# Filler matmuls on the tensor engine during the start-up phase, to hold its clock up

A Trainium2 kernel in raw Bass, reviewed for correctness before it was run.

## The reference

~~~python
import numpy as np
import jax
import jax.numpy as jnp
def _softmax(x, axis=-1):
    return jax.nn.softmax(x, axis=axis)
def _gelu(x):
    return jax.nn.gelu(x, approximate=True)
def _silu(x):
    return jax.nn.silu(x)
def _sigmoid(x):
    return jax.nn.sigmoid(x)
def _layernorm(x, axis=-1, eps=1e-05):
    m = jnp.mean(x, axis=axis, keepdims=True)
    v = jnp.var(x, axis=axis, keepdims=True)
    return (x - m) / jnp.sqrt(v + eps)
def _scatter_add(tgt, idx, src, axis=0):
    return tgt.at[idx].add(src)
def _segment_sum(src, seg, n):
    return jax.ops.segment_sum(src, seg, n)
kernel_name = 'mk_seq_preln_d1_jaxref_r8_2ebc8a'
def setup_inputs(seed: int=0):
    np.random.seed(seed)
    _w = jnp.asarray
    def _L0_attn_setup():
        import jax, jax.numpy as jnp
        import numpy as np
        HIDDEN = 256
        N_HEADS = 16
        HEAD_DIM = HIDDEN // N_HEADS
        def rotate_half(x):
            x1, x2 = jnp.split(x, 2, axis=-1)
            return jnp.concatenate([-x2, x1], axis=-1)
        key = jax.random.key(seed)
        k0, k1, k2, k3, k4 = jax.random.split(key, 5)
        B, S = (1, 256)
        scale = 1.0 / np.sqrt(HIDDEN)
        return {'hidden_states': jax.random.normal(k0, (B, S, HIDDEN), dtype=jnp.float32), 'Wq': jax.random.normal(k1, (HIDDEN, HIDDEN), dtype=jnp.float32) * scale, 'Wk': jax.random.normal(k2, (HIDDEN, HIDDEN), dtype=jnp.float32) * scale, 'Wv': jax.random.normal(k3, (HIDDEN, HIDDEN), dtype=jnp.float32) * scale, 'Wo': jax.random.normal(k4, (HIDDEN, HIDDEN), dtype=jnp.float32) * scale, 'gate': jnp.zeros((1, N_HEADS, 1, 1), dtype=jnp.float32)}
    _L0_attn_in = _L0_attn_setup()
    def _L0_ffn_setup():
        import jax, jax.numpy as jnp
        import numpy as np
        B, S, D, H = (4, 256, 256, 1024)
        def fwht(x):
            orig_shape = x.shape
            n = orig_shape[-1]
            x = x.reshape(-1, n)
            h = 1
            while h < n:
                xb = x.reshape(-1, n // (2 * h), 2, h)
                a = xb[:, :, 0, :]
                b = xb[:, :, 1, :]
                x = jnp.stack([a + b, a - b], axis=2).reshape(-1, n)
                h *= 2
            scale = jnp.asarray(1.0 / np.sqrt(n), dtype=x.dtype)
            return (x * scale).reshape(orig_shape)
        key = jax.random.key(seed)
        kx, k1, k2, k3 = jax.random.split(key, 4)
        x = jax.random.normal(kx, (B, S, D), dtype=jnp.float32)
        W1 = jax.random.normal(k1, (H, D), dtype=jnp.float32) * (1.0 / np.sqrt(D))
        W2 = jax.random.normal(k2, (D, H), dtype=jnp.float32) * (1.0 / np.sqrt(H))
        W3 = jax.random.normal(k3, (H, D), dtype=jnp.float32) * (1.0 / np.sqrt(D))
        return {'x': x, 'W1': W1, 'W2': W2, 'W3': W3}
    _L0_ffn_in = _L0_ffn_setup()
    _d = {'L0_attn_hidden_states': _L0_attn_in['hidden_states'], 'L0_attn_Wq': _L0_attn_in['Wq'], 'L0_attn_Wk': _L0_attn_in['Wk'], 'L0_attn_Wv': _L0_attn_in['Wv'], 'L0_attn_Wo': _L0_attn_in['Wo'], 'L0_attn_gate': _L0_attn_in['gate'], 'L0_ffn_W1': _L0_ffn_in['W1'], 'L0_ffn_W2': _L0_ffn_in['W2'], 'L0_ffn_W3': _L0_ffn_in['W3']}
    _x0 = _d['L0_attn_hidden_states']
    _d['L0_attn_hidden_states'] = jax.random.normal(jax.random.fold_in(jax.random.key(seed), 1), (4, 256, 256), dtype=_x0.dtype)
    del _x0
    return _d
def reference(L0_attn_hidden_states, L0_attn_Wq, L0_attn_Wk, L0_attn_Wv, L0_attn_Wo, L0_attn_gate, L0_ffn_W1, L0_ffn_W2, L0_ffn_W3):
    def _L0_attn_ref(hidden_states, Wq, Wk, Wv, Wo, gate):
        import jax, jax.numpy as jnp
        import numpy as np
        HIDDEN = 256
        N_HEADS = 16
        HEAD_DIM = HIDDEN // N_HEADS
        def rotate_half(x):
            x1, x2 = jnp.split(x, 2, axis=-1)
            return jnp.concatenate([-x2, x1], axis=-1)
        B, S, H = hidden_states.shape
        q = hidden_states @ Wq.T
        k = hidden_states @ Wk.T
        v = hidden_states @ Wv.T
        inv_freq = 1.0 / 10000.0 ** (jnp.arange(0, H, 2, dtype=jnp.float32) / H)
        t = jnp.arange(S, dtype=jnp.float32)
        freqs = t[:, None] * inv_freq[None, :]
        emb = jnp.concatenate([freqs, freqs], axis=-1)[None]
        cos, sin = (jnp.cos(emb), jnp.sin(emb))
        q = q * cos + rotate_half(q) * sin
        k = k * cos + rotate_half(k) * sin
        def split_heads(x):
            return x.reshape(B, S, N_HEADS, HEAD_DIM).transpose(0, 2, 1, 3)
        q, k, v = (split_heads(q), split_heads(k), split_heads(v))
        k_feat = jax.nn.elu(k) + 1.0
        memory = jnp.einsum('bhsd,bhse->bhde', k_feat, v)
        norm_term = k_feat.sum(axis=2)
        q_feat = jax.nn.elu(q) + 1.0
        mem_out = jnp.einsum('bhsd,bhde->bhse', q_feat, memory)
        denom = jnp.einsum('bhsd,bhd->bhs', q_feat, norm_term)[..., None]
        mem_out = mem_out / denom
        scale = 1.0 / jnp.sqrt(jnp.float32(HEAD_DIM))
        scores = jnp.einsum('bhqd,bhkd->bhqk', q, k) * scale
        attn = jnp.einsum('bhqk,bhkd->bhqd', jax.nn.softmax(scores, axis=-1), v)
        g = jax.nn.sigmoid(gate)
        combined = g * mem_out + (1.0 - g) * attn
        combined = combined.transpose(0, 2, 1, 3).reshape(B, S, H)
        return combined @ Wo.T
    def _L0_ffn_ref(x, W1, W2, W3):
        import jax, jax.numpy as jnp
        import numpy as np
        B, S, D, H = (4, 256, 256, 1024)
        def fwht(x):
            orig_shape = x.shape
            n = orig_shape[-1]
            x = x.reshape(-1, n)
            h = 1
            while h < n:
                xb = x.reshape(-1, n // (2 * h), 2, h)
                a = xb[:, :, 0, :]
                b = xb[:, :, 1, :]
                x = jnp.stack([a + b, a - b], axis=2).reshape(-1, n)
                h *= 2
            scale = jnp.asarray(1.0 / np.sqrt(n), dtype=x.dtype)
            return (x * scale).reshape(orig_shape)
        up_gate = jnp.einsum('bsd,hd->bsh', x, W1)
        up_lin = jnp.einsum('bsd,hd->bsh', x, W3)
        hidden = jax.nn.silu(up_gate) * up_lin
        hidden = fwht(hidden)
        out = jnp.einsum('bsh,dh->bsd', hidden, W2)
        return out
    x = L0_attn_hidden_states
    x = x + _L0_attn_ref(_layernorm(x, axis=-1), L0_attn_Wq, L0_attn_Wk, L0_attn_Wv, L0_attn_Wo, L0_attn_gate)
    x = x + _L0_ffn_ref(_layernorm(x, axis=-1), L0_ffn_W1, L0_ffn_W2, L0_ffn_W3)
    return x
_drawn_inputs = setup_inputs
def setup_inputs(seed=0):
    import zlib
    import numpy as np
    out = dict(_drawn_inputs(seed))
    spreads = {'L0_attn_gate': (0.0, 2.0)}
    factors = {}
    for name, (base, spread) in spreads.items():
        noise = np.random.default_rng([zlib.crc32(name.encode()), seed]).standard_normal(out[name].shape)
        drawn = base * np.exp(spread * noise) if base else spread * noise
        out[name] = jnp.asarray(drawn.astype(out[name].dtype))
    for name, factor in factors.items():
        out[name] = (out[name] * factor).astype(out[name].dtype)
    return out
~~~

## The kernel before

This version passed the check below.

Parts that the change does not touch are left out, as marked.

~~~python
from contextlib import ExitStack
import numpy as np
import concourse.bass as bass
from concourse import mybir
F32 = mybir.dt.float32
F32R = mybir.dt.float32r
ALU = mybir.AluOpType
ACT = mybir.ActivationFunctionType
AX = mybir.AxisListType
P = 128
NB, S, D = 4, 256, 256
NH, HD = 16, 16
FF = 1024
TT = S // P
DC = D // P
FC = FF // P
NG = NH // 4
HH = NH // DC
STRIP = 32
VW = HD + 1
ROW_STEP = 8
ROW_AT = (0, 4, 5)
MAXROW = 2
EPS = 1e-5
SCALE = HD ** -0.5
C_ID, C_HAD, C_COS, C_SIN, C_MASK = 0, P, 2 * P, 2 * P + S, 2 * P + 2 * S
NCONST = C_MASK + HH
# ... lines 28 to 43 left out
def build(nc, x, wqT, wkT, wvT, woT, gate, w1T, w3T, w2T, const, out):
    with ExitStack() as ctx:
        def sb(name, shape, dt=F32):
            return ctx.enter_context(nc.sbuf_tensor(name, shape, dt))
        def sem(name):
            return ctx.enter_context(nc.semaphore(name))
        def bank(name):
            return ctx.enter_context(nc.psum_tensor(name, [P, 2, 256], F32))
        score_bank = [bank("score_bank0"), bank("score_bank1")]
        exp_bank = [bank("exp_bank0"), bank("exp_bank1")]
        pv_bank = bank("pv_bank")
        misc_bank = [bank("misc_bank0"), bank("misc_bank1")]
# ... lines 56 to 99 left out
        k_stack = sb("k_stack", [P, NH, S], F32R)
        v_strips = [sb("v_strips0", [P, TT, NH, STRIP]), sb("v_strips1", [P, TT, NH, STRIP])]
        kfT = sb("kfT", [P, TT, D])
        mem = sb("mem", [P, DC, HH, STRIP])
# ... lines 104 to 121 left out
        w13_in = [sem("w1_in"), sem("w3_in")]
        (const_in, w2_in, wo_in, gate_in, pad_zero, mhalf_set, wo_zero, stack_zero, zeros_set, v_const, mem_zero, wqkv_hi_s, wqkv_lo_s, w13_hi_s, w1_lo_s, w3_lo_s,
         had_ps, had_sb, fly, w2_hi_s, w2_lo_s, gate_exp, gate_s) = [sem(n) for n in (
             "const_in w2_in wo_in gate_in pad_zero mhalf_set wo_zero stack_zero zeros_set v_const mem_zero wqkv_hi_s wqkv_lo_s w13_hi_s w1_lo_s w3_lo_s "
             "had_ps had_sb fly w2_hi_s w2_lo_s gate_exp gate_s").split()]
        (ln_stats, ln_mv, ln_ve, ln_rstd, ln_xn, hT_ps, hT_hi_s, hT_lo_s, h2T_ps, h2T_hi_s, h2T_lo_s) = [
# ... lines 128 to 140 left out
        ROUNDS = range(-1, NB + 1)
        def hT_bank(b):
            return pv_bank if b == 1 else misc_bank[0]
        def head_bank(b, c):
            return exp_bank[c] if b == 1 else qk_bank[c]
        def chunk(b, c):
            return FC * b + c if 0 <= b < NB else None
        def chunk_bank(n):
            return (exp_bank if n % FC in (7, 0, 1, 2) else score_bank)[n % 2]
        def stack_count(b):
            return 16 * (6 + 7 * b)
        def has(b):
            return 0 <= b < NB
        PIECES = (slice(0, 2), slice(2, 3), slice(3, 4))
        NP = len(PIECES)
        LN_ORDER = []
# ... lines 157 to 162 left out
        LN = {key: n for n, key in enumerate(LN_ORDER)}
# ... lines 164 to 236 left out
        def _(act):
# ... lines 238 to 255 left out
            def evac_v(b):
                act.wait_ge(v_ps, b + 1)
                if b < 2:
                    act.wait_ge(v_const, 4)
                else:
                    act.wait_ge(pv_group, NG * (b - 1))
                act.activation(v_strips[b % 2][:, :, :, 0:HD],
                               v_bank[b][:].rearrange("p t (h e) -> p t h e", e=HD), ACT.Copy).then_inc(v_sb, 1)
            def exp_elu(b):
# ... lines 265 to 286 left out
            def exp_head(b, h):
# ... lines 288 to 290 left out
                if NH * b + h == 0:
                    act.wait_ge(had_ps, 4)
                act.activation(prob[:, h % 8], exp_bank[h % 2][:], ACT.Exp, scale=SCALE).then_inc(prob_s, 1)
            def evac_att(b, u):
                gs = PIECES[u]
# ... lines 296 to 484 left out
        def _(dve):
            def zeros_and_ones():
                for k in range(2):
                    dve.memset(v_strips[k][:], 0.0).then_inc(v_const, 1)
                dve.memset(mem[:], 0.0).then_inc(mem_zero, 1)
                dve.memset(rowmax_pad[:, NH * TT:], 0.0).then_inc(pad_zero, 1)
                dve.wait_ge(v_const, 2)
                for k in range(2):
                    dve.memset(v_strips[k][:, :, :, HD:VW], 1.0).then_inc(v_const, 1)
            def ln_statistics(n):
                which, b = LN_ORDER[n]
# ... lines 496 to 708 left out
                if r == 0:
                    butterfly(dve, 2)
                ffn_gate(chunk(r - 1, 6))
                if has(r):
                    combine(r, 0)
                if has(r + 1):
                    row_maxima(r + 1, (0,))
                if has(r):
                    combine(r, 1)
                if has(r + 1):
                    row_maxima(r + 1, (1,))
                    memory_strips(r + 1)
            ffn_gate(chunk(NB - 1, 7))
            second_residual(NB - 1)
        @block.tensor
        def _(pe):
            free = {}
            def claim(bank):
                if bank.name in free:
                    pe.wait_ge(*free[bank.name])
                return bank
            def three(out_ap, lhs, rhs, start, stop, **kw):
                pe.matmul(out_ap, lhs[0], rhs[0], start=start, stop=False, **kw)
                pe.matmul(out_ap, lhs[0], rhs[1], start=False, stop=False, **kw)
                return pe.matmul(out_ap, lhs[1], rhs[0], start=False, stop=stop, **kw)
            def transpose_rows(n):
                which, b = LN_ORDER[n]
                done, reader = ((hT_ps, hT_lo_s), (h2T_ps, h2T_lo_s))[which - 1]
                if n == 0:
                    pe.wait_ge(const_in, 16)
                pe.wait_ge(ln_xn, TT * (n + 1))
                bank = claim(hT_bank(b) if which == 1 else pv_bank)
                for c in range(DC):
                    for tt in range(TT):
                        mm = pe.transpose(bank[:, c, tt * P:tt * P + P], xn[:, tt, c * P:c * P + P], ident)
                mm.then_inc(done, 1)
                free[bank.name] = (reader, b + 1)
            def project_qk(b, part):
                if part == 0:
                    pe.wait_ge(hT_hi_s, b + 1)
                    pe.wait_ge(hT_lo_s, b + 1)
                if part < 2 and b == 0:
                    pe.wait_ge(wqkv_hi_s, part + 1)
                    pe.wait_ge(wqkv_lo_s, part + 1)
                c, m = divmod(part, 2)
                bank = claim(head_bank(b, c)) if m == 0 else head_bank(b, c)
                cols = slice(c * P, c * P + P)
                for k in range(DC):
                    mm = three(bank[:, m, :], (wqkv_hi[:, m, k, cols], wqkv_lo[:, m, k, cols]),
                               (hT_hi[:, k, :], hT_lo[:, k, :]), k == 0, k == DC - 1)
                if m == 1:
                    mm.then_inc(qk_ps, 1)
                free[bank.name] = (rope_prod, 4 * (b + 1))
            def project_v(b, tt):
                if b == 0:
                    pe.wait_ge(wqkv_hi_s, 3)
                    pe.wait_ge(wqkv_lo_s, 3)
                bank = claim(v_bank[b]) if tt == 0 else v_bank[b]
                rows = slice(tt * P, tt * P + P)
                for k in range(DC):
                    mm = three(bank[:, tt, :], (hT_hi[:, k, rows], hT_lo[:, k, rows]),
                               (wqkv_hi[:, 2, k, :], wqkv_lo[:, 2, k, :]), k == 0, k == DC - 1)
                if tt == TT - 1:
                    mm.then_inc(v_ps, 1)
                free[bank.name] = (v_sb, b + 1)
            def scores(b, heads):
                for h in heads:
                    if h % HH == 0:
                        pe.wait_ge(stack_in[h // HH], stack_count(b))
                    bank = claim(score_bank[h % 2])
                    for tt in range(TT):
                        mm = pe.matmul(bank[:, tt, :], q_stack[:, h, tt * P:tt * P + P], k_stack[:, h, :],
                                       start=True, stop=True)
                    mm.then_inc(score_ps, 1)
                    free[bank.name] = (rowmax_s, NH * b + h + 1)
            def transpose_max(b):
                pe.wait_ge(rowmax_s, NH * (b + 1))
                if b == 0:
                    pe.wait_ge(pad_zero, 1)
                bank = claim(pv_bank)
                pe.transpose(bank[:, 0, 0:P], rowmax_pad[:], ident).then_inc(maxT_ps, 1)
                free[bank.name] = (nm_lo_s, b + 1)
            def shifted_scores(b, h):
                if h == 0:
                    pe.wait_ge(maxrow_in, 32 * (b + 1))
                bank = claim(exp_bank[h % 2])
                for tt in range(TT):
                    mm = pe.matmul(bank[:, tt, :], k_stack[:, h, tt * P:tt * P + P], q_stack[:, h, :],
                                   start=True, stop=True)
                mm.then_inc(exp_ps, 1)
                free[bank.name] = (prob_s, NH * b + h + 1)
            def product_v(b, g, tt):
                if g == 0 and tt == 0:
                    pe.wait_ge(v_sb, b + 1)
                bank, half = (pv_bank, g % 2) if g < 3 else (misc_bank[1], 0)
                if tt == 0:
                    pe.wait_ge(prob_s, NH * b + 4 * g + 4)
                    if g != 1:
                        claim(bank)
                for j in range(4):
                    h = 4 * g + j
                    mm = pe.matmul(bank[STRIP * j:STRIP * j + STRIP, half, :], v_strips[b % 2][:, tt, h, :],
                                   prob[:, h % 8, tt, :], start=(tt == 0), stop=(tt == TT - 1))
                if tt == TT - 1:
                    mm.then_inc(pv_group, 1)
                free[bank.name] = (att_sb, NP * b + (1, 1, 2, 3)[g])
            def transpose_features(b):
                pe.wait_ge(feat_s, b + 1)
                bank = claim(misc_bank[0])
                for tt in range(TT):
                    for c in range(DC):
                        mm = pe.transpose(bank[:, tt, c * P:c * P + P], feat[:, c, 1, tt * P:tt * P + P], ident)
                mm.then_inc(kfT_ps, 1)
                free[bank.name] = (kfT_sb, b + 1)
            def memory(b):
                pe.wait_ge(kfT_sb, b + 1)
                pe.wait_ge(v_sb, b + 1)
                bank = claim(misc_bank[0])
                for c in range(DC):
                    for tt in range(TT):
                        mm = pe.matmul(bank[:, c, 0:HH * VW], kfT[:, tt, c * P:c * P + P],
                                       v_strips[b % 2][:, tt, HH * c:HH * c + HH, 0:VW],
                                       start=(tt == 0), stop=(tt == TT - 1))
                mm.then_inc(mem_ps, 1)
                free[bank.name] = (mem_sb, 2 * (b + 1))
            def read_memory(b, c):
                pe.wait_ge(mem_sb, 2 * (b + 1))
                bank = claim(misc_bank[c])
                for u in range(2):
                    mm = pe.matmul(bank[:, u, :], mem[:, c, 4 * u:4 * u + 4, :].rearrange("p h e -> p (h e)"),
                                   feat[:, c, 0, :], start=True, stop=True)
                mm.then_inc(lin_ps, 1)
                free[bank.name] = (lin_sb, 2 * b + c + 1)
            def residual_in(b):
                bank = claim(pv_bank)
                for tt in range(TT):
                    pe.matmul(bank[:, tt, :], ident, xs[:, b, tt, :], start=(tt == 0), stop=False, skip_group_check=True)
            def project_out(b, g):
                if g == 0 and b == 0:
                    pe.wait_ge(wo_in, 64)
                pe.wait_ge(comb_s, NP * b + (1, 1, 2, 3)[g])
                bank = pv_bank
                for tt in range(TT):
                    mm = pe.matmul(bank[:, tt, :], att[:, g, tt * P:tt * P + P], wo[:, g, :],
                                   start=False, stop=(g == NG - 1), skip_group_check=True)
                if g == NG - 1:
                    mm.then_inc(wo_ps, 1)
                free[bank.name] = (x2_s, b + 1)
            def ffn_up(n, m):
                if n is None:
                    return
                b, c = divmod(n, FC)
                if m == 0 and c == 0:
                    if b == 0:
                        pe.wait_ge(w13_hi_s, 2)
                        pe.wait_ge(w1_lo_s, 4)
                        pe.wait_ge(w3_lo_s, 4)
                    pe.wait_ge(h2T_hi_s, b + 1)
                bank = claim(chunk_bank(n)) if m == 0 else chunk_bank(n)
                cols = slice(c * P, c * P + P)
                for k in range(DC):
                    for w in (w13_hi, w13_lo):
                        pe.matmul(bank[:, m, :], w[:, m, k, cols], h2T_hi[:, k, :], start=(k == 0 and w is w13_hi), stop=False)
                if m == 0 and c == 0:
                    pe.wait_ge(h2T_lo_s, b + 1)
                for k in range(DC):
                    mm = pe.matmul(bank[:, m, :], w13_hi[:, m, k, cols], h2T_lo[:, k, :], start=False, stop=(k == DC - 1))
                if m == 1:
                    mm.then_inc(up_ps, 1)
                free[bank.name] = (hid_s, n + 1)
            def ffn_down(n):
                if n is None:
                    return
                b, c = divmod(n, FC)
                if n == 0:
                    pe.wait_ge(w2_hi_s, 1)
                    pe.wait_ge(w2_lo_s, 1)
                pe.wait_ge(hid_hi_s, n + 1)
                bank = claim(down_bank) if c == 0 else down_bank
                for tt in range(TT):
                    for w in (w2_hi, w2_lo):
                        pe.matmul(bank[:, tt, :], hid_hi[:, n % 3, tt * P:tt * P + P], w[:, c, :],
                                  start=(c == 0 and tt == 0 and w is w2_hi), stop=False, skip_group_check=True)
                pe.wait_ge(hid_lo_s, n + 1)
                for tt in range(TT):
                    mm = pe.matmul(bank[:, tt, :], hid_lo[:, n % 3, tt * P:tt * P + P], w2_hi[:, c, :],
                                   start=False, stop=(c == FC - 1), skip_group_check=True)
                mm.then_inc(down_ps, 1)
                free[bank.name] = (y_s, TT * (b + 1))
            def hadamard(u):
                if u == 0:
                    pe.wait_ge(w2_in, 16)
                bank = claim(had_bank[u % 2])
                for k in range(2):
                    mm = pe.matmul(bank[:, k, :], had, w2_in_raw[:, 2 * u + k, :], start=True, stop=True)
                mm.then_inc(had_ps, 1)
                free[bank.name] = (had_sb, u + 1)
            UP_AT = ((),) * 10 + ((0,), (1,), (2,), (3,), (4,), (5,))
            UP_IN_EXP = {0: (4, 0), 1: (4, 1), 3: (5, 0), 4: (5, 1), 8: (6, 0), 11: (6, 1)}
            DOWN_IN_EXP = {2: 2, 7: 3, 12: 4}
            transpose_rows(0)
            for part in range(4):
                project_qk(0, part)
            transpose_rows(1)
            for tt in range(TT):
                project_v(0, tt)
            for part in range(4):
                project_qk(1, part)
            scores(0, (0, 1))
            for tt in range(TT):
                project_v(1, tt)
            for r in range(0, NB + 1):
                for h in range(NH):
                    if has(r) and h >= 2:
                        scores(r, (h,))
                    if h < 4 and r >= 1 and has(r + 1):
                        project_qk(r + 1, h)
                    if h >= 12 and r == 0:
                        hadamard(h - 12)
                    if h == 6 and r == 0:
                        transpose_features(0)
                    if h == 8 and r == 0:
                        memory(0)
                    if h == 0 and has(r - 1):
                        residual_in(r - 1)
                    if 1 <= h < 5 and has(r - 1):
                        project_out(r - 1, h - 1)
                    if h in (9, 10) and r >= 1 and has(r + 1):
                        project_v(r + 1, h - 9)
                    if h == 8 and has(r - 1):
                        transpose_rows(LN[(2, r - 1)])
                    if h in (6, 7):
                        ffn_up(chunk(r - 2, 7), h - 6)
                    if h == 10:
                        ffn_down(chunk(r - 2, 7))
                    for i in UP_AT[h]:
                        ffn_up(chunk(r - 1, i // 2), i % 2)
                if has(r):
                    transpose_max(r)
                    read_memory(r, 0)
                    read_memory(r, 1)
                for m in range(2):
                    ffn_up(chunk(r - 1, 3), m)
                ffn_down(chunk(r - 1, 0))
                ffn_down(chunk(r - 1, 1))
                for h in range(NH):
                    if has(r):
                        shifted_scores(r, h)
                    if h in UP_IN_EXP:
                        c, m = UP_IN_EXP[h]
                        ffn_up(chunk(r - 1, c), m)
                    if has(r) and h >= 5 and h % 4 in (1, 2):
                        product_v(r, h // 4 - 1, h % 4 - 1)
                    if h == 7 and has(r + 2):
                        transpose_rows(LN[(1, r + 2)])
                    if h in DOWN_IN_EXP:
                        ffn_down(chunk(r - 1, DOWN_IN_EXP[h]))
                if r == NB:
                    for m in range(2):
                        ffn_up(chunk(r - 1, 7), m)
                if has(r + 1):
                    transpose_features(r + 1)
                ffn_down(chunk(r - 1, 5))
                if has(r + 1):
                    scores(r + 1, (0, 1))
                if has(r):
                    for tt in range(TT):
                        product_v(r, NG - 1, tt)
                if has(r + 1):
                    memory(r + 1)
                ffn_down(chunk(r - 1, 6))
            ffn_down(chunk(NB - 1, 7))
def kernel(L0_attn_hidden_states, L0_attn_Wq, L0_attn_Wk, L0_attn_Wv, L0_attn_Wo, L0_attn_gate,
           L0_ffn_W1, L0_ffn_W2, L0_ffn_W3):
    import concourse.bacc as bacc
    from concourse.bass_utils import run_bass_kernel_spmd
    def turned(w):
        return np.ascontiguousarray(np.asarray(w).T)
    def by_dim(w):
        return np.ascontiguousarray(np.asarray(w).T.reshape(D, DC, HH, HD).transpose(0, 1, 3, 2).reshape(D, D))
    gates = np.ascontiguousarray(np.repeat(np.asarray(L0_attn_gate).reshape(NG, 4).T, STRIP, axis=0))
    arrays = {
        "x": np.ascontiguousarray(L0_attn_hidden_states),
        "wqT": by_dim(L0_attn_Wq), "wkT": by_dim(L0_attn_Wk), "wvT": turned(L0_attn_Wv), "woT": turned(L0_attn_Wo),
        "gate": gates,
        "w1T": turned(L0_ffn_W1), "w3T": turned(L0_ffn_W3), "w2T": turned(L0_ffn_W2),
        "const": shape_constants(),
    }
    nc = bacc.Bacc("TRN2", target_bir_lowering=False, num_devices=1)
    aps = [nc.dram_tensor(f"in_{n}", a.shape, F32, kind="ExternalInput").ap() for n, a in arrays.items()]
    out = nc.dram_tensor("out_y", (NB, S, D), F32, kind="ExternalOutput").ap()
    build(nc, *aps, out)
    r = run_bass_kernel_spmd(nc, [{f"in_{n}": a for n, a in arrays.items()}], core_ids=[0])
    return r.results[0]["out_y"]
~~~

## The change

The tensor engine's clock is halved when it has been idle and rises only after a few microseconds of sustained work. The change issues filler matmuls in the kernel's opening: three before the first transposes, two before the first query/key projection and four after the first value projection, where the engine would otherwise wait for the normalisation and the hi/lo splits. They read the constant-filled `v_strips[0]` once `v_const` reaches 4, and write `exp_bank[0]`, which is not yet in use. `project_qk(1, ...)` later overwrites that bank with `start=True`, so the filler results are never read.

~~~diff
--- before.py
+++ after.py
@@ -905,14 +905,22 @@
                 free[bank.name] = (had_sb, u + 1)
             UP_AT = ((),) * 10 + ((0,), (1,), (2,), (3,), (4,), (5,))
             UP_IN_EXP = {0: (4, 0), 1: (4, 1), 3: (5, 0), 4: (5, 1), 8: (6, 0), 11: (6, 1)}
             DOWN_IN_EXP = {2: 2, 7: 3, 12: 4}
+            def keep_clock(count):
+                for _ in range(count):
+                    pe.matmul(exp_bank[0][:], v_strips[0][:, 0, 0:4, :].rearrange("p h e -> p (h e)"),
+                              v_strips[0][:, 0, :, :].rearrange("p h e -> p (h e)"), start=True, stop=True)
+            pe.wait_ge(v_const, 4)
+            keep_clock(3)
             transpose_rows(0)
+            keep_clock(2)
             for part in range(4):
                 project_qk(0, part)
             transpose_rows(1)
             for tt in range(TT):
                 project_v(0, tt)
+            keep_clock(4)
             for part in range(4):
                 project_qk(1, part)
             scores(0, (0, 1))
             for tt in range(TT):
~~~

## The check

The check is the build for the chip, then a run in the instruction-level simulator with its race detector on. The run must end, and the outputs must be finite and agree with the reference within bounds. The ways it can end:

A. it passes
B. a data race: two accesses to the same memory (SBUF, PSUM or DRAM) that nothing orders, a PSUM bank conflict among them
C. a semaphore race: a wait that different increments can meet, or an increment or clear that is not ordered with a wait and can change what the wait sees
D. deadlock or hang: instructions wait on each other for ever, whether the build finds the cycle, the simulator stops, or the run times out
E. NaN or inf turns up in an output or on the way
F. wrong values: finite, but they differ from the reference by more than the check allows
G. a read of memory that was never written or still holds another tile's data, or an access out of bounds
H. the build refuses the kernel: no space, an operand or instruction that the hardware rules do not allow, or a check of the builder such as low-precision accumulation
I. the chip stops the program with an error

## The review, before the run

**1. `v_strips[0]`: filler reads against `evac_v(0)`.** The fillers treat this buffer as a constant, but it is the live value buffer of batch 0. Its writers are the DVE memsets in `zeros_and_ones` and the ScalarE copy in `evac_v(b)` for even `b`.

- The memsets are ordered before every filler by `pe.wait_ge(v_const, 4)`. Two zero fills plus two one fills give exactly 4.
- `evac_v(0)` waits on `act.wait_ge(v_ps, b + 1)`, that is `v_ps >= 1`, and on `v_const >= 4`. It then writes `v_strips[0][:, :, :, 0:HD]`.
- `v_ps` becomes 1 at the last matmul of `project_v(0, 1)`. `keep_clock(3)` and `keep_clock(2)` precede that matmul on the in-order tensor engine, so the increment covers their reads.
- `keep_clock(4)` is issued after the `project_v(0, tt)` loop, so the increment does not cover its reads. From that moment ScalarE may write columns 0..15 of every strip while four matmuls read `v_strips[0][:, 0, :, :]` as moving operand and `v_strips[0][:, 0, 0:4, :]` as stationary operand.

The byte ranges overlap: token tile 0, all 16 heads, elements 0..15 of each 32-wide strip. The fillers carry no `then_inc`, and neither wait shown in `evac_v(0)` covers them.

An accidental order would need ScalarE to wait, before `evac_v(0)`, on something that PE signals after the fillers, such as `qk_ps >= 3` or `score_ps`. `evac_v` shows no such wait. The ScalarE program order is not shown, but batch 0's value copy would naturally precede work on batch 1's projection.

The window is wide as well. Each filler streams 512 fp32 columns, so four of them take a microsecond or more after `v_ps` fires. The values read do not matter, since the results are discarded, but a race detector reports the write after an unfinished read regardless.

**2. Deadlock through the new `v_const` wait.** PE now waits for all four memsets before `transpose_rows(0)`. If DVE called `zeros_and_ones` only after work that needs `hT_ps`, the two engines would block each other. The call site is not shown. The memsets need no data and are natural first work while `x` is loading, so this is a smaller risk.

**3. `exp_bank[0]`.** The first shown claim of it is `project_qk(1, 0)` through `head_bank(1, 0)`, on the same in-order engine and with `start=True`. `free` has no entry for it then, unless a hidden `v_bank[0]` or `qk_bank` aliases it. The layout hints otherwise: `exp_bank` is chosen for batch 1 precisely because `qk_bank` is still busy with batch 0. An alias would itself be a conflict. `keep_clock` sets no `free` entry and needs none, because nobody reads the filler output.

**4. Shapes and hardware limits.** The stationary operand is 4 × 32 = 128 columns and the moving operand is 16 × 32 = 512. The output `[P, 2, 256]` is 512 fp32, exactly one bank, within the bank limit in the Trainium skill's PSUM page. Both rearranges merge contiguous dimensions. `memory` already pairs a 2-D output with a 3-D moving operand, so the differing ranks are not a concern. Both operands are F32.

**5. Uninitialised reads and numerics.** The memsets fill the whole of `v_strips[0]`, pad columns included, so the fillers see finite data. No result depends on them. `start=True, stop=True` opens and closes each group, and the later projection overwrites the bank.

**6. Semaphore counts.** The fillers increment nothing, so every existing wait target is unchanged. `v_const` only gains a waiter.

The place that deserves the least trust is `keep_clock(4)`, directly after the value projection that releases `evac_v(0)`. Reading a buffer that is never rewritten, or moving this group before the last `project_v(0, ...)` matmul, would close it.

Chances: A 8%, B 81%, C 1%, D 6%, E 0.5%, F 1%, G 1%, H 1%, I 0.5%.

Forecast: B.

## The result

The version failed with a data race.

~~~text
RaceCondition: Single-core race (core 0)
WRITE(v_strips0) without proper synchronization with prior op READ(v_strips0) which is PE instruction #53, but this WRITE is only synchronized with PE instructions through #49.
Prior Instruction I-1843 :  PE Matmult out=[dt.float32@exp_bank0_set:[[512, 128], [1, 512]]] in=[dt.float32@v_strips0_set:[[1024, 128], [1, 512]], dt.float32@v_strips0_set:[[1024, 128], [1, 128]]] start_tensor_calc=True stop_tensor_calc=True tile_size=(128, 128) tile_position=(0, 0) 
Current Instruction I-200 : ACT Activation wait:S[v_const]>=4 out=[dt.float32@v_strips0_set:[[1024, 128], [32, 32], [1, 16]]] in=[dt.float32@down_bank_set:[[512, 128], [1, 512]], 0, 1, 0] func=ActivationFunctionType.Copy  update:S[v_sb]++1
~~~

## The repair

A later version passed the same check. Against the failing version:

~~~diff
--- before.py
+++ after.py
@@ -478,21 +478,21 @@
                 for c in range(2, FC if r == NB else FC - 1):
                     hid_low(chunk(r - 1, c))
                     if c == 3 and has(r + 2):
                         ln_power(LN[(1, r + 2)])
                     if c == 4 and has(r):
                         norm_linear(r)
         @block.vector
         def _(dve):
             def zeros_and_ones():
+                dve.memset(mem[:], 0.0).then_inc(mem_zero, 1)
                 for k in range(2):
                     dve.memset(v_strips[k][:], 0.0).then_inc(v_const, 1)
-                dve.memset(mem[:], 0.0).then_inc(mem_zero, 1)
                 dve.memset(rowmax_pad[:, NH * TT:], 0.0).then_inc(pad_zero, 1)
                 dve.wait_ge(v_const, 2)
                 for k in range(2):
                     dve.memset(v_strips[k][:, :, :, HD:VW], 1.0).then_inc(v_const, 1)
             def ln_statistics(n):
                 which, b = LN_ORDER[n]
                 if which == 1:
                     dve.wait_ge(x_in[b], 16)
                 else:
@@ -901,23 +901,23 @@
                 bank = claim(had_bank[u % 2])
                 for k in range(2):
                     mm = pe.matmul(bank[:, k, :], had, w2_in_raw[:, 2 * u + k, :], start=True, stop=True)
                 mm.then_inc(had_ps, 1)
                 free[bank.name] = (had_sb, u + 1)
             UP_AT = ((),) * 10 + ((0,), (1,), (2,), (3,), (4,), (5,))
             UP_IN_EXP = {0: (4, 0), 1: (4, 1), 3: (5, 0), 4: (5, 1), 8: (6, 0), 11: (6, 1)}
             DOWN_IN_EXP = {2: 2, 7: 3, 12: 4}
             def keep_clock(count):
+                zero = mem[:].rearrange("p c h e -> p (c h e)")
                 for _ in range(count):
-                    pe.matmul(exp_bank[0][:], v_strips[0][:, 0, 0:4, :].rearrange("p h e -> p (h e)"),
-                              v_strips[0][:, 0, :, :].rearrange("p h e -> p (h e)"), start=True, stop=True)
-            pe.wait_ge(v_const, 4)
-            keep_clock(3)
+                    pe.matmul(exp_bank[0][:], zero[:, 0:P], zero, start=True, stop=True)
+            pe.wait_ge(mem_zero, 1)
+            keep_clock(5)
             transpose_rows(0)
             keep_clock(2)
             for part in range(4):
                 project_qk(0, part)
             transpose_rows(1)
             for tt in range(TT):
                 project_v(0, tt)
             keep_clock(4)
             for part in range(4):
~~~

## Which parts matter

Each of these was run through the same check:

- only the part of the repair at lines 487 to 489 (from `for k in range(2):`) of the failing version: failed with a data race, as before
- only the part of the repair at lines 910 to 914 (from `for _ in range(count):`) of the failing version: passed the check

## Why

**The fault.** `keep_clock` reads `v_strips[0]` as both matmul operands, and `keep_clock(4)` is issued after the last matmul of `project_v(0, 1)`. That matmul's increment releases batch 0's value evacuation to write the same buffer, and nothing makes the evacuation wait for the fillers.

**The instruction count.** Count the tensor engine's matmuls and transposes in code order, one number each and none for waits:

| Call | Instructions | Running total |
|---|---|---|
| `keep_clock(3)` | 3 | 3 |
| `transpose_rows(0)` | 4 | 7 |
| `keep_clock(2)` | 2 | 9 |
| `project_qk(0, part)`, four parts of 6 | 24 | 33 |
| `transpose_rows(1)` | 4 | 37 |
| `project_v(0, tt)`, two of 6 | 12 | 49 |
| `keep_clock(4)` | 4 | 53 |

Number 49 is the last matmul of `project_v(0, 1)`, which carries `mm.then_inc(v_ps, 1)`. Numbers 50 to 53 are the four fillers, which carry no increment.

`evac_v(0)` waits for `act.wait_ge(v_ps, b + 1)` and `act.wait_ge(v_const, 4)`. The first orders ScalarE behind PE up to 49, and the second orders it behind the memsets. Neither covers 50 to 53. The message says the same: the read is "PE instruction #53" and the write is "only synchronized with PE instructions through #49".

**The overlap.** The moving operand covers the first 512 of 1024 elements per partition, which is token tile 0. The Activation writes 32 strips of 16 elements at step 32. Sixteen of those strips lie in tile 0, so 256 elements per partition are both read and written. The five earlier fillers are numbered 1 to 3 and 8 to 9, so `v_ps` does cover them.

**The repair.** The cure is in the part at lines 910 to 914, which passed when run alone. The fillers now read `zero = mem[:].rearrange(...)`, and PE waits with `pe.wait_ge(mem_zero, 1)` instead of on `v_const`.

- The memset of `mem` increments `mem_zero` once, so the wait orders the fillers after the zeros.
- The later writer of `mem` is not printed. `memory(b)` releases its bank on `mem_sb`, the same semaphore `read_memory` waits on before it reads `mem`. By these waits that writer should consume batch 0's `memory(0)` result.
- `memory(0)` sits in the first round at `h == 8`, after all fillers on the in-order engine. A wait on `mem_ps` therefore covers them. The passing run agrees.

This removes the conflicting access rather than hiding it from the checker.

**What has nothing to do with it.** The memset reorder at lines 487 to 489 failed with a data race when run alone. It puts the zeroing of `mem` first, so the new wait can be met earlier, which is a matter of timing. The change from `keep_clock(3)` to `keep_clock(5)` adds two fillers ahead of `transpose_rows(0)`. It lies in the passing part and was not run separately, but nothing in the ordering depends on it.

**Smaller alternatives, not run.** One is to issue `keep_clock(4)` before `project_v(0, TT - 1)`, so that `v_ps` covers it. Another is to read `v_strips[1]`, whose writer `evac_v(1)` needs `v_ps >= 2`, and PE gives that only after all the fillers.

**Not settled.** No timing is shown, so it is unknown how far the write and the reads really overlap, or whether the fillers keep the clock up.

## On a chip

The ordering is missing on a chip too, since the engines synchronise only through semaphores (the Trainium skill's "Trainium Architecture — The Big Picture"), so a filler could read a mix of old and new values. By the code this would not change an output: the fillers only read `v_strips[0]`, and their result in `exp_bank[0]` is overwritten by `project_qk(1, ...)` with `start=True`. No chip run is shown.

## The review in hindsight

The review named the cause and chose the right letter. The deciding step was to stop treating `v_strips[0]` as a constant and list its second writer: "The values read do not matter, since the results are discarded, but a race detector reports the write after an unfinished read regardless." It then split the fillers by position around the `v_ps` increment and found that only `keep_clock(4)` is uncovered. The message confirms this with 49 against 53.

Two small points remain. It gave "four of them take a microsecond or more" as support, but the verdict needs no duration, because an access that nothing orders is reported as such. Its advice to read "a buffer that is never rewritten" is stricter than necessary. `mem` is written again later, and the repair passed; by the waits printed, that write depends on PE work issued after the fillers.

Its deadlock suspicion about the new `v_const` wait did not come true: the tensor engine was past that wait, at instruction #53, in the reported race.

## What to carry to other kernels

Dummy instructions are real accesses to the checker, even when their results are thrown away. When filler work borrows a buffer, list every later writer of that buffer and find the semaphore increment each one waits for. An increment covers nothing issued after the instruction that carries it on that engine, so a filler placed just after it is exposed unless the writer also waits for something later. Check that each later writer is ordered after the last filler, for example by waiting for an increment carried by it or by a later matmul or transpose of that engine, that the fillers wait for the buffer's earlier writes, and that every other use of the memory they write is ordered against them.
